# A change to a kernel

A Trainium2 kernel in raw Bass. Each change is traced through the code before it is run; then its result is given, and at the end why.

## The inputs

From the reference program:

~~~python
kernel_name = 'mk_seq_preln_d1_jaxref_r8_221f88'
~~~

The reference program's inputs, by name, type and shape:

~~~text
L0_attn_x: float32 [4, 1024, 128]
L0_attn_dn_g: float32 [128]
L0_attn_dn_b: float32 [128]
L0_attn_gates_w: float32 [128, 384]
L0_attn_gates_b: float32 [384]
L0_attn_lr_w: float32 [128, 1]
L0_attn_lr_b: float32 [1]
L0_attn_out_w: float32 [128, 128]
L0_attn_out_b: float32 [128]
L0_attn_mn_g: float32 [128]
L0_attn_mn_b: float32 [128]
L0_attn_w1: float32 [128, 128]
L0_attn_b1: float32 [128]
L0_attn_w2: float32 [128, 128]
L0_attn_b2: float32 [128]
L0_ffn_gate_w: float32 [8, 128]
L0_ffn_expert_w: float32 [8, 128, 128]
~~~

## The kernel

This version passes the check below. Parts that the changes do not touch are left out, as marked.

~~~python
from contextlib import ExitStack
import concourse.bass as bass
from concourse import mybir
P = 128
Q = 32
EPS = 1e-5
ALU = mybir.AluOpType
ACT = mybir.ActivationFunctionType
AX_X = mybir.AxisListType.X
F32 = mybir.dt.float32
def delta_block_kernel(
    nc: bass.Bass,
    x: bass.AP, dn_g: bass.AP, dn_b: bass.AP, gates_w: bass.AP, gates_b: bass.AP,
    lr_w: bass.AP, lr_b: bass.AP, out_w: bass.AP, out_b: bass.AP,
    mn_g: bass.AP, mn_b: bass.AP, w1: bass.AP, b1: bass.AP, w2: bass.AP, b2: bass.AP,
    gate_w: bass.AP, expert_w: bass.AP,
    out: bass.AP,
):
    NS, L, C = x.shape
    E, F, _ = expert_w.shape
    T = L // P
    NIT = T // 2
    NB = P // Q
    TN = T * NS
    KVW = 2 * C + 1
    EH = E // 2
    SET = 2 * NB
    ADDS = 3
    assert C == P and F == P and NS == 4 and TN == Q and E == 8 and T % 2 == 0
    x_v = x.rearrange("n (t p) c -> p t n c", p=P)
    out_v = out.rearrange("n (t p) c -> p t n c", p=P)
    with ExitStack() as ctx:
        def sb(name, shape):
            return ctx.enter_context(nc.sbuf_tensor(name, shape, F32))
        def sem(name):
            return ctx.enter_context(nc.semaphore(name))
        def pair(name):
            return [sem(f"{name}{s}") for s in range(2)]
        def each(name):
            return [sem(f"{name}{n}") for n in range(NS)]
        ps = ctx.enter_context(nc.psum_tensor("ps", [P, 8, 512], F32))
        def tiles(bank, width=P):
            return ps[:, bank, 0:NS * width].rearrange("p (n c) -> p n c", n=NS)
# ... lines 44 to 65 left out
        kv_all = sb("kv_all", [P, T, NS * 2 * C])
        g_all = sb("g_all", [P, T, NS * P])
        lr_all = sb("lr_all", [P, TN])
        gd_all = sb("gd_all", [P, Q, TN])
        lt = sb("lt", [P, Q, Q])
        xi = sb("xi", [P, Q, Q])
        prod = sb("prod", [P, Q * Q])
        dT_all = sb("dT_all", [P, Q, TN])
        d_all = sb("d_all", [P, Q, TN])
        st = [sb(f"st{s}", [P, NS, 6]) for s in range(2)]
        mv = [sb(f"mv{s}", [P, NS, 2]) for s in range(2)]
# ... lines 77 to 82 left out
        kv = [sb(f"kv{s}", [P, NS, 2 * C]) for s in range(2)]
        sq = sb("sq", [P, NS, C])
        ss = [sb(f"ss{s}", [P, NS]) for s in range(2)]
        sn = [sb(f"sn{s}", [P, NS]) for s in range(2)]
        rn = [sb(f"rn{s}", [P, NS]) for s in range(2)]
        kT = [sb(f"kT{s}", [P, NS * P]) for s in range(2)]
        gg = [sb(f"gg{s}", [P, NS, P]) for s in range(2)]
        kvs = [sb(f"kvs{s}", [P, NS, 2 * C]) for s in range(2)]
        gs = [sb(f"gs{s}", [P, NS, P]) for s in range(2)]
        lrs = [sb(f"lrs{s}", [P, NS]) for s in range(2)]
        tt = [sb(f"tt{s}", [P, NS, P]) for s in range(2)]
        da = [sb(f"da{s}", [P, NS, 2 * Q]) for s in range(2)]
        yT = [sb(f"yT{s}", [P, NS, Q]) for s in range(2)]
        y64 = [sb(f"y64{s}", [2 * Q, NS, 2 * Q]) for s in range(2)]
        wT = [sb(f"wT{s}", [P, NS, P]) for s in range(2)]
        uu = sb("uu", [P, NS, 2 * C])
        sm = sb("sm", [P, NS, 2 * C])
        mT = sb("mT", [P, NS * C])
        mw = sb("mw", [P, NS * C])
# ... lines 102 to 108 left out
        hid = wT
        zT = tt
        mx = [sb(f"mx{s}", [P, NS]) for s in range(2)]
        eq = [sb(f"eq{s}", [P, NS, E]) for s in range(2)]
        m2 = [sb(f"m2{s}", [P, NS]) for s in range(2)]
        oh = [sb(f"oh{s}", [P, NS, E]) for s in range(2)]
        ea, ed, es = [[t[:, :, :].rearrange("p a b -> p (a b)")[:, b * EH * F:(b + 1) * EH * F].rearrange("p (e f) -> p e f", e=EH)
                       for b in range(2)] for t in (gd_all, lt, xi)]
        x_loaded, x_rest, e_loaded = pair("x_loaded"), sem("x_rest"), sem("e_loaded")
        kvw_loaded, w_loaded = sem("kvw_loaded"), sem("w_loaded")
        id_zero, id_ready, consts_ready = sem("id_zero"), sem("id_ready"), sem("consts_ready")
        bqB_ready, wqT_mm, wqT_ready = sem("bqB_ready"), sem("wqT_mm"), sem("wqT_ready")
        stats_done, mv_done, var_done, ab_done = sem("stats_done"), sem("mv_done"), sem("var_done"), sem("ab_done")
        sd_done, rr_done, nb_done, h_done = sem("sd_done"), sem("rr_done"), sem("nb_done"), pair("h_done")
        xh_ready, xT_mm, xnT_ready, xnT_kept = sem("xh_ready"), pair("xT_mm"), sem("xnT_ready"), pair("xnT_kept")
        kv_mm, kv_ready, lr_ready = pair("kv_mm"), pair("kv_ready"), sem("lr_ready")
        ss_done, sn_done, rn_done, k_ready, kv_kept = (sem("ss_done"), sem("sn_done"), pair("rn_done"),
                                                       sem("k_ready"), pair("kv_kept"))
        kT_mm, kT_ready, g_mm, g_ready, g_kept, gd_done = (pair("kT_mm"), sem("kT_ready"), pair("g_mm"),
                                                           sem("g_ready"), pair("g_kept"), pair("gd_done"))
        xi_ready, lt_done, elim, dT_done, d_done = (sem("xi_ready"), sem("lt_done"), sem("elim"), sem("dT_done"),
                                                    sem("d_done"))
        ewT_mm, ewT_ready, gwT_ready = sem("ewT_mm"), sem("ewT_ready"), sem("gwT_ready")
        kvs_loaded, gs_loaded, blocks_set = pair("kvs_loaded"), pair("gs_loaded"), sem("blocks_set")
        ya_mm, yb_mm, ya_ready, yb_ready = sem("ya_mm"), sem("yb_mm"), sem("ya_ready"), sem("yb_ready")
        za_mm, zb_mm, za_ready, zb_ready = pair("za_mm"), pair("zb_mm"), sem("za_ready"), sem("zb_ready")
        y64_mm, y64_ready, t12_mm, t12_ready = pair("y64_mm"), sem("y64_ready"), pair("t12_mm"), sem("t12_ready")
        wT_mm, wT_ready = pair("wT_mm"), sem("wT_ready")
        u_mm, u_ready, lru_ready, sm_ready = each("u_mm"), each("u_ready"), each("lru_ready"), each("sm_ready")
        sm_mm = [pair(f"sm_mm{n}_") for n in range(NS)]
        fold_mm, fold_out, cb_ready = sem("fold_mm"), sem("fold_out"), sem("cb_ready")
        xns_loaded, dl_mm, hcb_ready, h2_ready = pair("xns_loaded"), pair("dl_mm"), sem("hcb_ready"), pair("h2_ready")
        tn_ready, tT_mm, tT_ready, xb_ready = sem("tn_ready"), pair("tT_mm"), sem("tT_ready"), pair("xb_ready")
        hid_mm, hid_ready, out_mm, x1_ready = pair("hid_mm"), sem("hid_ready"), pair("out_mm"), pair("x1_ready")
        z_ready, zT_mm, zT_ready, ewI_ready = sem("z_ready"), pair("zT_mm"), sem("zT_ready"), sem("ewI_ready")
        gate_mm, oh_step, oh_ready = sem("gate_mm"), pair("oh_step"), sem("oh_ready")
        ea_mm, ed_mm, ea_done, ed_done, sum_done = (pair("ea_mm"), pair("ed_mm"), pair("ea_done"), pair("ed_done"),
                                                     pair("sum_done"))
        add_step, stored = pair("add_step"), sem("stored")
        dve_passed, pe_passed = sem("dve_passed"), sem("pe_passed")
        block = ctx.enter_context(nc.Block())
        def earlier(eng, semaphore, value):
            if not isinstance(value, int) or value > 0:
                eng.wait_ge(semaphore, value)
        def norms(i, s, second):
            return T + 2 * (2 * i + s) + second
        def after(i, s):
            return (i, 1) if s == 0 else (i + 1, 0)
        def two_ahead(eng, first, body):
            first()
            body(0, 0, True, True)
            body(0, 1, True, True)
            with eng.Fori(1, NIT - 1) as i:
                body(i, 0, True, True)
                body(i, 1, True, True)
            body(NIT - 1, 0, False, True)
            body(NIT - 1, 1, False, False)
        def in_turn(eng, body):
            body(0, 0)
            body(0, 1)
            with eng.Fori(1, NIT) as i:
                body(i, 0)
                body(i, 1)
        @block.sync
        def _(sp):
            sp.dma_start(x_all[:, 0], x_v[:, 0]).then_inc(x_loaded[0], 16)
            for dst, src in ((dng, dn_g.unsqueeze(1)), (dnb, dn_b.unsqueeze(1)), (wkvl[:, 0:2 * C], gates_w[:, C:3 * C]),
                             (wkvl[:, 2 * C:KVW], lr_w), (bkv[:, :], gates_b[C:3 * C].partition_broadcast(P)),
                             (lrb[:, :], lr_b.partition_broadcast(P))):
                sp.dma_start(dst, src).then_inc(kvw_loaded, 16)
            for t in range(1, T):
                sp.dma_start(x_all[:, t], x_v[:, t]).then_inc(x_loaded[1] if t == 1 else x_rest, 16)
            for dst, src in ((b2s[:, :], b2.partition_broadcast(P)), (wq[:, :], gates_w[:, 0:C]), (wo[:, :], out_w),
                             (w1s[:, :], w1), (w2s[:, :], w2), (bo[:, :], out_b.partition_broadcast(P)),
# ... lines 183 to 187 left out
            def keep_xn(i, s):
                sp.wait_ge(x_loaded[0], 16)
                sp.wait_ge(xnT_ready, 2 * i + s + 1)
                sp.dma_start(xnT_all[:, 2 * i + s, :], xnT[s][:, :]).then_inc(xnT_kept[s], 16)
            def keep_kv(i, s):
                sp.wait_ge(x_loaded[0], 16)
                sp.wait_ge(k_ready, 2 * i + s + 1)
                sp.dma_start(kv_all[:, 2 * i + s, :], kv[s][:, :, :].rearrange("p n c -> p (n c)")).then_inc(kv_kept[s], 16)
            def keep_g(i, s):
                sp.wait_ge(x_loaded[0], 16)
                sp.wait_ge(g_ready, 2 * i + s + 1)
                sp.dma_start(g_all[:, 2 * i + s, :], gg[s][:, :, :].rearrange("p n c -> p (n c)")).then_inc(g_kept[s], 16)
            def first1():
                keep_xn(0, 0)
                keep_xn(0, 1)
            def body1(i, s, ahead2, ahead1):
                nxt = after(i, s)
                keep_kv(i, s)
                if ahead2:
                    keep_xn(i + 1, s)
                keep_g(i, s)
            two_ahead(sp, first1, body1)
            for s in range(2):
                sp.wait_ge(kv_kept[s], 16 * NIT)
                sp.wait_ge(g_kept[s], 16 * NIT)
                sp.wait_ge(xnT_kept[s], 16 * NIT)
            def stage2(i, s):
                sp.wait_ge(x_loaded[0], 16)
                earlier(sp, sm_mm[NS - 1][s], i)
                earlier(sp, y64_mm[s], i)
                sp.dma_start(gs[s][:, :, :].rearrange("p n c -> p (n c)"), g_all[:, 2 * i + s, :]).then_inc(gs_loaded[s], 16)
                sp.dma_start(kvs[s][:, :, :].rearrange("p n c -> p (n c)"), kv_all[:, 2 * i + s, :]).then_inc(kvs_loaded[s], 16)
            in_turn(sp, stage2)
            def stage3(i, s):
                sp.wait_ge(x_loaded[0], 16)
                earlier(sp, dl_mm[s], i)
                sp.dma_start(xns[s][:, :, :].rearrange("p n c -> p (n c)"), xnT_all[:, 2 * i + s, :]).then_inc(xns_loaded[s], 16)
            def store(i, s):
                sp.wait_ge(x_loaded[0], 16)
                for b in range(2):
                    sp.wait_ge(add_step[b], ADDS * (4 * i + 2 * s + 2))
                sp.dma_start(out_v[:, 2 * i + s], x_all[:, 2 * i + s]).then_inc(stored, 16)
# ... lines 230 to 242 left out
            sp.wait_ge(stored, 16 * T)
        @block.gpsimd
        def _(pool):
            nc.gpsimd.memset(ident[:], 0.0).then_inc(id_zero, 1)
            nc.gpsimd.memset(xi[:], 0.0).then_inc(id_zero, 1)
            pool.wait_ge(id_zero, 2)
            nc.gpsimd.affine_select(out=ident[:], in_=ident[:], compare_op=ALU.not_equal, fill=1.0, base=0,
                                    pattern=[[-1, P]], channel_multiplier=1).then_inc(id_ready, 1)
            nc.gpsimd.affine_select(out=xi[:], in_=xi[:], compare_op=ALU.not_equal, fill=1.0, base=0,
                                    pattern=[[1, Q], [-1, Q]], channel_multiplier=0).then_inc(xi_ready, 1)
            for e in range(E):
                nc.gpsimd.memset(desc[:, e:e + 1], float(E - e)).then_inc(consts_ready, 1)
            for s in range(2):
                nc.gpsimd.memset(tt[s][:], 0.0).then_inc(consts_ready, 1)
                nc.gpsimd.memset(da[s][:], 0.0).then_inc(consts_ready, 1)
            pool.wait_ge(xi_ready, 1)
            pool.wait_ge(consts_ready, E + 4)
            pool.wait_ge(w_loaded, 16 * 10)
            b2B = b2s[:, :].unsqueeze(1).broadcast_to([P, NS, C])
            def diagonals(i, s):
                pool.wait_ge(g_ready, 2 * i + s + 1)
                for b in range(NB):
                    r = slice(Q * b, Q * b + Q)
                    nc.gpsimd.tensor_copy(
                        gd_all[r, :, bass.ds((2 * i + s) * NS, NS)].rearrange("p c n -> p n c"),
                        gg[s][r, :, Q * b:Q * b + Q]).then_inc(gd_done[s], 1)
                    pool.wait_ge(gd_done[s], NB * i + b + 1)
            def plus_b2(i, s):
                pool.wait_ge(h_done[s], i + 1)
                nc.gpsimd.tensor_tensor(x_all[:, 2 * i + s], x_all[:, 2 * i + s], b2B, ALU.add)
            def both(i, s):
                diagonals(i, s)
                plus_b2(i, s)
            both(0, 0)
            both(0, 1)
            with pool.Fori(1, NIT - 1) as i:
                both(i, 0)
                both(i, 1)
            both(NIT - 1, 0)
            plus_b2(NIT - 1, 1)
            pool.wait_ge(ewT_ready, 1)
            nc.gpsimd.tensor_tensor(ewT[:], ewT[:], ident[:, :].unsqueeze(1).broadcast_to([P, E, F]), ALU.add).then_inc(ewI_ready, 1)
            pool.wait_ge(dT_done, 1)
            pool.wait_ge(d_done, 1)
            def blocks(i, s):
                earlier(pool, wT_mm[s], i)
                earlier(pool, t12_mm[s], i)
                earlier(pool, sm_mm[NS - 1][s], i)
                at = bass.ds((2 * i + s) * NS, NS)
                for b in range(NB):
                    r = slice(Q * b, Q * b + Q)
                    nc.gpsimd.tensor_copy(tt[s][r, :, Q * b:Q * b + Q],
                                          dT_all[r, :, at].rearrange("p r n -> p n r")).then_inc(blocks_set, 1)
                    pool.wait_ge(blocks_set, SET * (2 * i + s) + 2 * b + 1)
                    if b < 3:
                        nc.gpsimd.tensor_copy(da[s][r, :, Q * (b % 2):Q * (b % 2) + Q],
                                              d_all[r, :, at].rearrange("p r n -> p n r")).then_inc(blocks_set, 1)
                        pool.wait_ge(blocks_set, SET * (2 * i + s) + 2 * b + 2)
                nc.gpsimd.tensor_copy(lrs[s][:, :], lr_all[:, at]).then_inc(blocks_set, 1)
                pool.wait_ge(blocks_set, SET * (2 * i + s + 1))
            in_turn(pool, blocks)
            pool.wait_ge(cb_ready, 1)
            def hcb_(i, s):
                nc.gpsimd.tensor_tensor(h_all[:, 2 * i + s], h_all[:, 2 * i + s], cb[:], ALU.add).then_inc(hcb_ready, 1)
            def xb_(i, s):
                pool.wait_ge(h2_ready[s], i + 1)
                nc.gpsimd.tensor_tensor(x_all[:, 2 * i + s], x_all[:, 2 * i + s], h_all[:, 2 * i + s], ALU.add).then_inc(xb_ready[s], 1)
            def total(i, s, n):
                b, k = n % 2, 4 * i + 2 * s + n // 2
                pool.wait_ge(sum_done[b], k + 1)
                nc.gpsimd.tensor_tensor(es[b][:, 0:2], es[b][:, 0:2], es[b][:, 2:4], ALU.add).then_inc(add_step[b], 1)
                pool.wait_ge(add_step[b], ADDS * k + 1)
                nc.gpsimd.tensor_tensor(es[b][:, 0], es[b][:, 0], es[b][:, 1], ALU.add).then_inc(add_step[b], 1)
                pool.wait_ge(add_step[b], ADDS * k + 2)
                nc.gpsimd.tensor_tensor(x_all[:, 2 * i + s, n], es[b][:, 0], x_all[:, 2 * i + s, n], ALU.add).then_inc(add_step[b], 1)
            def first3():
                hcb_(0, 0)
                xb_(0, 0)
                hcb_(0, 1)
                xb_(0, 1)
            def body3(i, s, ahead2, ahead1):
                nxt = after(i, s)
                if ahead2:
                    hcb_(i + 1, s)
                    xb_(i + 1, s)
# ... lines 328 to 333 left out
        def _(act):
            def roots1(i, s):
                act.wait_ge(ab_done, 2 * i + s + 1)
                nc.scalar.activation(sd[s][:], ab[s][:], ACT.Sqrt).then_inc(sd_done, 1)
            def h1(i, s):
                act.wait_ge(nb_done, 2 * i + s + 1)
                for n in range(NS):
                    last = nc.scalar.activation(h_all[:, 2 * i + s, n], x_all[:, 2 * i + s, n], ACT.Identity,
                                                bias=nb[s][:, n:n + 1], scale=rr[s][:, 0, n:n + 1])
                last.then_inc(h_done[s], 1)
            def xn1(i, s):
                act.wait_ge(xT_mm[s], i + 1)
                earlier(act, kv_mm[s], NS * i)
                earlier(act, xnT_kept[s], 16 * i)
                nc.scalar.activation(xnT[s][:], ps[:, 0, :], ACT.Identity, bias=dnb, scale=dng).then_inc(xnT_ready, 1)
            def norms1(i, s):
                earlier(act, rn_done[s], i)
                for n in range(NS):
                    act.wait_ge(kv_ready[s], NS * i + n + 1)
                    last = nc.scalar.activation(sq[:, n], kv[s][:, n, 0:C], ACT.Square, accum_out=ss[s][:, n:n + 1])
                last.then_inc(ss_done, 1)
                act.wait_ge(ss_done, 2 * i + s + 1)
                nc.scalar.activation(sn[s][:], ss[s][:], ACT.Sqrt).then_inc(sn_done, 1)
            def kT1(i, s):
                act.wait_ge(kT_mm[s], i + 1)
                earlier(act, g_mm[s], i)
                nc.scalar.copy(kT[s][:], ps[:, 5, :]).then_inc(kT_ready, 1)
            def gram1(i, s):
                act.wait_ge(g_mm[s], i + 1)
                earlier(act, g_kept[s], 16 * i)
                earlier(act, gd_done[s], NB * i)
                nc.scalar.copy(gg[s][:].rearrange("p n c -> p (n c)"), ps[:, 6, :]).then_inc(g_ready, 1)
            def first1():
                roots1(0, 0)
                act.wait_ge(kvw_loaded, 16 * 6)
                xn1(0, 0)
                roots1(0, 1)
                h1(0, 0)
                xn1(0, 1)
                norms1(0, 0)
            def body1(i, s, ahead2, ahead1):
                nxt = after(i, s)
                if ahead2:
# ... lines 377 to 392 left out
            act.wait_ge(wqT_mm, 1)
            nc.scalar.copy(wqT[:], ps[:, 0, 0:C])
            nc.scalar.copy(gwT[:], ps[:, 0, C:C + E]).then_inc(wqT_ready, 1)
            act.wait_ge(ewT_mm, 2)
            for q in range(2):
                last = nc.scalar.copy(ewT[:, EH * q:EH * q + EH, :].rearrange("p e f -> p (e f)"), ps[:, 1 + q, :])
            last.then_inc(ewT_ready, 1)
            def ya(i, s):
                act.wait_ge(ya_mm, 2 * i + s + 1)
                earlier(act, za_mm[s], i)
                nc.scalar.copy(yT[s][0:Q], ps[0:Q, 0, 0:NS * Q]).then_inc(ya_ready, 1)
            def za(i, s):
                act.wait_ge(za_mm[s], i + 1)
                nc.scalar.mul(tt[s][0:Q, :, Q:2 * Q], ps[0:Q, 0, NS * Q:2 * NS * Q].rearrange("p (n c) -> p n c", n=NS), -1.0)
                nc.scalar.mul(da[s][Q:2 * Q, :, 0:Q], ps[Q:2 * Q, 0, 2 * NS * Q:3 * NS * Q].rearrange("p (n c) -> p n c", n=NS),
                              -1.0).then_inc(za_ready, 1)
            def y64_(i, s):
                act.wait_ge(y64_mm[s], i + 1)
                earlier(act, t12_mm[s], i)
                nc.scalar.copy(y64[s][:], ps[0:2 * Q, 2, 0:2 * NS * Q]).then_inc(y64_ready, 1)
            def wT_(i, s):
                act.wait_ge(wT_mm[s], i + 1)
                earlier(act, u_mm[NS - 1], 2 * i)
                nc.scalar.mul(wT[s][:], ps[:, 5, :], -1.0).then_inc(wT_ready, 1)
            def u_(i, s, n):
                act.wait_ge(u_mm[n], 2 * i + s + 1)
                earlier(act, sm_mm[n][1 - s], i + s)
                nc.scalar.copy(uu[:, n, 0:C], tiles(3 + n % 2)[:, n]).then_inc(u_ready[n], 1)
            def first2():
                ya(0, 0)
                za(0, 0)
                y64_(0, 0)
                wT_(0, 0)
            def body2(i, s, ahead2, ahead1):
                u_(i, s, 0)
                u_(i, s, 1)
                if ahead1:
                    ya(*after(i, s))
                u_(i, s, 2)
                u_(i, s, 3)
                if ahead1:
                    za(*after(i, s))
                    y64_(*after(i, s))
                    wT_(*after(i, s))
            two_ahead(act, first2, body2)
            act.wait_ge(fold_mm, 1)
            nc.scalar.copy(mT[:], ps[:, 0, :]).then_inc(fold_out, 1)
            act.wait_ge(fold_mm, 2)
            nc.scalar.copy(mw[:], ps[:, 1, :]).then_inc(fold_out, 1)
            act.wait_ge(fold_mm, 3)
            nc.scalar.copy(gn[:].rearrange("p n c -> p (n c)"), ps[:, 2, :]).then_inc(fold_out, 1)
            def root(i, s, second):
                act.wait_ge(var_done, norms(i, s, second) + 1)
                nc.scalar.activation(sd[s][:, 0], ab[s][:, 0], ACT.Sqrt).then_inc(sd_done, 1)
            def tT_(i, s):
                act.wait_ge(tT_mm[s], i + 1)
                earlier(act, hid_mm[s], i)
                nc.scalar.activation(tT[s][:].rearrange("p n c -> p (n c)"), ps[:, 1, :], ACT.Identity, bias=mnb,
                                     scale=mng).then_inc(tT_ready, 1)
            def hid_(i, s):
                act.wait_ge(hid_mm[s], i + 1)
                earlier(act, out_mm[s], i)
                nc.scalar.activation(hid[s][:].rearrange("p n c -> p (n c)"), ps[:, 2, :], ACT.Relu,
                                     bias=b1c).then_inc(hid_ready, 1)
            def zT_(i, s):
                act.wait_ge(zT_mm[s], i + 1)
                nc.scalar.copy(zT[s][:].rearrange("p n c -> p (n c)"), ps[:, 1, :]).then_inc(zT_ready, 1)
            def zs_(i, s):
                earlier(act, zT_mm[s], i)
                act.wait_ge(nb_done, T + 2 * i + s + 1)
                for n in range(NS):
                    last = nc.scalar.activation(zv[s][:, n], x_all[:, 2 * i + s, n], ACT.Identity, bias=nb[s][:, n:n + 1],
                                                scale=rr[s][:, 0, n:n + 1])
                last.then_inc(z_ready, 1)
# ... lines 467 to 475 left out
            def first3():
# ... lines 477 to 489 left out
                mask(0, 0, 2)
            def body3(i, s, ahead2, ahead1):
                nxt = after(i, s)
                if ahead2:
# ... lines 494 to 513 left out
        def _(dve):
            bkvB = bkv[:, :]
            nc.vector.memset(sm[:], 0.0).then_inc(sm_ready[0], 1)
            def norm_a(s, k, src):
# ... lines 518 to 525 left out
                dve.wait_ge(mv_done, k + 1)
                nc.vector.tensor_scalar(ab[s][:, 0], mv[s][:, :, 1], EPS, None, ALU.add).then_inc(var_done, 1)
            def stats1(i, s):
                norm_a(s, 2 * i + s, lambda n: x_all[:, 2 * i + s, n])
                dve.wait_ge(var_done, 2 * i + s + 1)
                nc.vector.scalar_tensor_tensor(ab[s][:, 1], ab[s][:, 0], EPS, mv[s][:, :, 1], ALU.mult,
                                               ALU.add).then_inc(ab_done, 1)
# ... lines 533 to 560 left out
            def first1():
                dve.wait_ge(x_loaded[0], 16)
                stats1(0, 0)
                scale1(0, 0)
                dve.wait_ge(x_loaded[1], 16)
                stats1(0, 1)
                scale1(0, 1)
                dve.wait_ge(x_rest, 16 * (T - 2))
                dve.wait_ge(kvw_loaded, 16 * 6)
            def body1(i, s, ahead2, ahead1):
                nxt = after(i, s)
                kv1(i, s)
# ... lines 573 to 580 left out
            for s in range(2):
                dve.wait_ge(gd_done[s], NB * NIT)
            nc.vector.transpose(lt[:].rearrange("p c r -> p (c r)"), gd_all[:].rearrange("p c t -> p (c t)")).then_inc(lt_done, 1)
            dve.wait_ge(lt_done, 1)
# ... lines 585 to 594 left out
            dve.wait_ge(elim, 2 * (Q - 1))
            nc.vector.transpose(dT_all[:].rearrange("p r t -> p (r t)"), xi[:].rearrange("p r c -> p (r c)")).then_inc(dT_done, 1)
            nc.vector.transpose(d_all[:], xi[:].rearrange("p r c -> p c r")).then_inc(d_done, 1)
            def yb(i, s):
                dve.wait_ge(yb_mm, 2 * i + s + 1)
                earlier(dve, zb_mm[s], i)
                nc.vector.tensor_copy(yT[s][2 * Q:3 * Q].rearrange("p n c -> p (n c)"),
                                      ps[2 * Q:3 * Q, 1, 0:NS * Q]).then_inc(yb_ready, 1)
            def zb(i, s):
                dve.wait_ge(zb_mm[s], i + 1)
                nc.vector.tensor_scalar(tt[s][2 * Q:3 * Q, :, 3 * Q:4 * Q],
                                        ps[2 * Q:3 * Q, 1, NS * Q:2 * NS * Q].rearrange("p (n c) -> p n c", n=NS), -1.0, None,
                                        ALU.mult).then_inc(zb_ready, 1)
            def t12(i, s):
                dve.wait_ge(t12_mm[s], i + 1)
                nc.vector.tensor_scalar(tt[s][0:2 * Q, :, 2 * Q:4 * Q],
                                        ps[0:2 * Q, 2, 2 * NS * Q:4 * NS * Q].rearrange("p (n c) -> p n c", n=NS), -1.0, None,
                                        ALU.mult).then_inc(t12_ready, 1)
            def lru(i, s, n):
                dve.wait_ge(u_ready[n], 2 * i + s + 1)
                nc.vector.tensor_scalar(uu[:, n, C:2 * C], uu[:, n, 0:C], lrs[s][:, n:n + 1], None,
                                        ALU.mult).then_inc(lru_ready[n], 1)
            def add_sm(i, s, n):
                dve.wait_ge(sm_mm[n][s], i + 1)
                nc.vector.tensor_tensor(sm[:, n], ps[:, 6 + n % 2, 0:2 * C], sm[:, n], ALU.add).then_inc(sm_ready[n], 1)
            def first2():
                yb(0, 0)
                zb(0, 0)
                t12(0, 0)
            def body2(i, s, ahead2, ahead1):
                lru(i, s, 0)
                lru(i, s, 1)
                if ahead1:
                    yb(*after(i, s))
                lru(i, s, 2)
                lru(i, s, 3)
                if ahead1:
                    zb(*after(i, s))
                for n in range(NS):
                    add_sm(i, s, n)
                if ahead1:
                    t12(*after(i, s))
            two_ahead(dve, first2, body2)
            dve.wait_ge(fold_mm, 4)
            nc.vector.tensor_tensor(cb[:], tiles(3), bo[:, :].unsqueeze(1).broadcast_to([P, NS, C]), ALU.add).then_inc(cb_ready, 1)
            def inverse_root(s, k):
                dve.wait_ge(sd_done, k + 1)
                nc.vector.reciprocal(rr[s][:, 0], sd[s][:, 0]).then_inc(rr_done, 1)
                dve.wait_ge(rr_done, k + 1)
            def resid(i, s):
                dve.wait_ge(dl_mm[s], i + 1)
                dve.wait_ge(hcb_ready, 2 * i + s + 1)
                nc.vector.tensor_tensor(h_all[:, 2 * i + s], tiles(0), h_all[:, 2 * i + s], ALU.add).then_inc(h2_ready[s], 1)
                dve.wait_ge(h2_ready[s], i + 1)
                dve.sem_inc(dve_passed, 1)
                norm_a(s, norms(i, s, 0), lambda n: h_all[:, 2 * i + s, n])
            def tn_(i, s):
                inverse_root(s, norms(i, s, 0))
                earlier(dve, tT_mm[s], i)
                for n in range(NS):
                    last = nc.vector.tensor_scalar(tnv[s][:, n], h_all[:, 2 * i + s, n], mv[s][:, n, 0:1], rr[s][:, 0, n:n + 1],
                                                   ALU.subtract, ALU.mult)
                last.then_inc(tn_ready, 1)
            def mlp_out(i, s):
                dve.wait_ge(out_mm[s], i + 1)
                dve.wait_ge(xb_ready[s], i + 1)
                nc.vector.tensor_tensor(x_all[:, 2 * i + s], tiles(2), x_all[:, 2 * i + s], ALU.add).then_inc(x1_ready[s], 1)
                dve.wait_ge(x1_ready[s], i + 1)
                dve.sem_inc(dve_passed, 1)
                norm_a(s, norms(i, s, 1), lambda n: x_all[:, 2 * i + s, n])
            def zscale(i, s):
                inverse_root(s, norms(i, s, 1))
                nc.vector.scalar_tensor_tensor(nb[s][:], mv[s][:, :, 0], -1.0, rr[s][:, 0], ALU.mult,
                                               ALU.mult).then_inc(nb_done, 1)
            def choose(i, s):
                def link(ins, k):
                    ins.then_inc(oh_step[s], 1)
                    dve.wait_ge(oh_step[s], 4 * i + k)
# ... lines 673 to 680 left out
            def mask(i, s, n):
                b, k = n % 2, 4 * i + 2 * s + n // 2
                dve.wait_ge(oh_ready, 2 * i + s + 1)
                dve.wait_ge(ed_mm[b], k + 1)
                earlier(dve, sum_done[b], k)
                nc.vector.tensor_tensor(ed[b], ps[:, 5 + 2 * b, :].rearrange("p (e f) -> p e f", e=EH),
                                        oh[s][:, n, EH:E].unsqueeze(2).broadcast_to([P, EH, F]), ALU.mult).then_inc(ed_done[b], 1)
            def join(i, s, n):
                b, k = n % 2, 4 * i + 2 * s + n // 2
                dve.wait_ge(ed_done[b], k + 1)
                dve.wait_ge(ea_done[b], k + 1)
                earlier(dve, add_step[b], ADDS * k)
                nc.vector.tensor_tensor(es[b], ed[b], ea[b], ALU.add).then_inc(sum_done[b], 1)
            def first3():
# ... lines 695 to 704 left out
                join(0, 0, 0)
            def body3(i, s, ahead2, ahead1):
                nxt = after(i, s)
                if ahead2:
# ... lines 709 to 725 left out
                if ahead1:
                    join(*nxt, 0)
            dve.wait_ge(consts_ready, E + 4)
            two_ahead(dve, first3, body3)
        @block.tensor
        def _(pe):
            pe.wait_ge(id_ready, 1)
            pe.wait_ge(kvw_loaded, 16 * 6)
            def four(bank, lhsT, rhs, ready, step=1):
                for n in range(NS):
                    last = nc.tensor.matmul(tiles(bank)[:, n], lhsT(n), rhs(n), start=True, stop=True)
                last.then_inc(ready, step)
            def turn(bank, src, ready):
                for n in range(NS):
                    last = nc.tensor.transpose(tiles(bank)[:, n], src(n), ident[:])
                last.then_inc(ready, 1)
            def xT1(i, s):
                pe.wait_ge(xh_ready, 2 * i + s + 1)
                earlier(pe, xnT_ready, 2 * i + s)
                turn(0, lambda n: xh[s][:, n], xT_mm[s])
            def kvm1(i, s):
                pe.wait_ge(xnT_ready, 2 * i + s + 1)
                earlier(pe, lr_ready, 2 * i + s)
                for n in range(NS):
                    nc.tensor.matmul(ps[:, 1 + n, 0:KVW], xnT[s][:, n * P:n * P + P], wkvl[:], start=True,
                                     stop=True).then_inc(kv_mm[s], 1)
            def kT1(i, s):
                pe.wait_ge(k_ready, 2 * i + s + 1)
                earlier(pe, kT_ready, 2 * i + s)
                turn(5, lambda n: kv[s][:, n, 0:C], kT_mm[s])
            def gram1(i, s):
                pe.wait_ge(kT_ready, 2 * i + s + 1)
                earlier(pe, g_ready, 2 * i + s)
                four(6, lambda n: kT[s][:, n * P:n * P + P], lambda n: kT[s][:, n * P:n * P + P], g_mm[s])
            def first1():
                xT1(0, 0)
                kvm1(0, 0)
                xT1(0, 1)
            def body1(i, s, ahead2, ahead1):
                nxt = after(i, s)
                if ahead1:
                    kvm1(*nxt)
                kT1(i, s)
                if ahead2:
                    xT1(i + 1, s)
                gram1(i, s)
            two_ahead(pe, first1, body1)
            pe.wait_ge(xnT_ready, T)
            pe.wait_ge(lr_ready, T)
            pe.wait_ge(e_loaded, 32)
            pe.wait_ge(w_loaded, 16 * 10)
            nc.tensor.transpose(ps[:, 0, 0:C], wq[:], ident[:])
            nc.tensor.transpose(ps[:, 0, C:C + E], gw[:], ident[0:E, 0:E]).then_inc(wqT_mm, 1)
            for q in range(2):
                turn(1 + q, lambda n: ew[:, EH * q + n], ewT_mm)
            pe.wait_ge(wqT_ready, 1)
            pe.wait_ge(ewT_ready, 1)
            pe.wait_ge(kT_ready, T)
            pe.wait_ge(g_ready, T)
            def ya(i, s):
                pe.wait_ge(blocks_set, SET * (2 * i + s + 1))
                pe.wait_ge(gs_loaded[s], 16 * (i + 1))
                earlier(pe, za_ready, 2 * i + s)
                earlier(pe, zb_ready, 2 * i + s)
                pe.sem_inc(pe_passed, 1)
                for bank, lo, ready in ((0, 0, ya_mm), (1, 2 * Q, yb_mm)):
                    hi = lo + Q
                    for n in range(NS):
                        last = nc.tensor.matmul(ps[lo:lo + Q, bank, n * Q:n * Q + Q], gs[s][hi:hi + Q, n, lo:lo + Q],
                                                tt[s][hi:hi + Q, n, hi:hi + Q], start=True, stop=True)
                    last.then_inc(ready, 1)
            def za(i, s):
                pe.wait_ge(ya_ready, 2 * i + s + 1)
                pe.sem_inc(pe_passed, 1)
                for n in range(NS):
                    nc.tensor.matmul(ps[0:Q, 0, (NS + n) * Q:(NS + n + 1) * Q], da[s][0:Q, n, 0:Q], yT[s][0:Q, n],
                                     start=True, stop=True)
                for n in range(NS):
                    last = nc.tensor.matmul(ps[Q:2 * Q, 0, (2 * NS + n) * Q:(2 * NS + n + 1) * Q], yT[s][0:Q, n],
                                            da[s][0:Q, n, 0:Q], start=True, stop=True)
                last.then_inc(za_mm[s], 1)
                pe.wait_ge(yb_ready, 2 * i + s + 1)
                pe.sem_inc(pe_passed, 1)
                for n in range(NS):
                    last = nc.tensor.matmul(ps[2 * Q:3 * Q, 1, (NS + n) * Q:(NS + n + 1) * Q], da[s][2 * Q:3 * Q, n, 0:Q],
                                            yT[s][2 * Q:3 * Q, n], start=True, stop=True)
                last.then_inc(zb_mm[s], 1)
            def y64_(i, s):
                pe.wait_ge(zb_ready, 2 * i + s + 1)
                earlier(pe, t12_ready, 2 * i + s)
                pe.sem_inc(pe_passed, 1)
                for n in range(NS):
                    last = nc.tensor.matmul(ps[0:2 * Q, 2, 2 * n * Q:2 * (n + 1) * Q], gs[s][2 * Q:4 * Q, n, 0:2 * Q],
                                            tt[s][2 * Q:4 * Q, n, 2 * Q:4 * Q], start=True, stop=True)
                last.then_inc(y64_mm[s], 1)
            def t12(i, s):
                pe.wait_ge(y64_ready, 2 * i + s + 1)
                pe.wait_ge(za_ready, 2 * i + s + 1)
                pe.sem_inc(pe_passed, 1)
                for n in range(NS):
                    last = nc.tensor.matmul(ps[0:2 * Q, 2, 2 * (NS + n) * Q:2 * (NS + n + 1) * Q], da[s][0:2 * Q, n, :],
                                            y64[s][:, n], start=True, stop=True)
                last.then_inc(t12_mm[s], 1)
            def uw(i, s):
                pe.wait_ge(t12_ready, 2 * i + s + 1)
                pe.wait_ge(kvs_loaded[s], 16 * (i + 1))
                earlier(pe, u_ready[2], 2 * i + s)
                earlier(pe, u_ready[3], 2 * i + s)
                for n in range(NS):
                    nc.tensor.matmul(tiles(3 + n % 2)[:, n], tt[s][:, n], kvs[s][:, n, C:2 * C], start=n < 2, stop=False,
                                     skip_group_check=True)
                earlier(pe, wT_ready, 2 * i + s)
                four(5, lambda n: kvs[s][:, n, 0:C], lambda n: tt[s][:, n], wT_mm[s])
            def u_(i, s, n):
                if n == 0:
                    pe.wait_ge(wT_ready, 2 * i + s + 1)
                if n >= 2:
                    pe.wait_ge(u_ready[n - 2], 2 * i + s + 1)
                earlier(pe, sm_ready[n], 2 * i + s + (1 if n == 0 else 0))
                nc.tensor.matmul(tiles(3 + n % 2)[:, n], wT[s][:, n], sm[:, n, 0:C], start=False, stop=True,
                                 skip_group_check=True).then_inc(u_mm[n], 1)
            def sm_(i, s, n):
                pe.wait_ge(lru_ready[n], 2 * i + s + 1)
                if n >= 2:
                    pe.wait_ge(sm_ready[n - 2], 2 * i + s + (2 if n == 2 else 1))
                nc.tensor.matmul(ps[:, 6 + n % 2, 0:2 * C], kvs[s][:, n, 0:C], uu[:, n], start=True,
                                 stop=True).then_inc(sm_mm[n][s], 1)
            def first2():
                ya(0, 0)
                za(0, 0)
                y64_(0, 0)
                t12(0, 0)
                uw(0, 0)
                pe.wait_ge(sm_ready[0], 1)
            def body2(i, s, ahead2, ahead1):
                nxt = after(i, s)
                u_(i, s, 0)
                u_(i, s, 1)
                if ahead1:
                    ya(*nxt)
                u_(i, s, 2)
                u_(i, s, 3)
                if ahead1:
                    za(*nxt)
                sm_(i, s, 0)
                sm_(i, s, 1)
                if ahead1:
                    y64_(*nxt)
                sm_(i, s, 2)
                sm_(i, s, 3)
                if ahead1:
                    t12(*nxt)
                    uw(*nxt)
            two_ahead(pe, first2, body2)
            for n in range(NS):
                pe.wait_ge(sm_ready[n], T + (1 if n == 0 else 0))
            turn(0, lambda n: sm[:, n, C:2 * C], fold_mm)
            pe.wait_ge(fold_out, 1)
            four(1, lambda n: mT[:, n * C:n * C + C], lambda n: wo[:], fold_mm)
            pe.wait_ge(fold_out, 2)
            nc.tensor.matmul(ps[:, 2, :], wqT[:], mw[:], start=True, stop=True).then_inc(fold_mm, 1)
            pe.wait_ge(bqB_ready, 1)
# ... lines 888 to 890 left out
            def delta(i, s):
                pe.wait_ge(xns_loaded[s], 16 * (i + 1))
                earlier(pe, h2_ready[1 - s], i + s)
                four(0, lambda n: xns[s][:, n], lambda n: gn[:, n], dl_mm[s])
            def tT_(i, s):
                pe.wait_ge(tn_ready, 2 * i + s + 1)
                earlier(pe, zT_ready, 2 * i + s)
                turn(1, lambda n: tnv[s][:, n], tT_mm[s])
            def hid_(i, s):
                pe.wait_ge(tT_ready, 2 * i + s + 1)
                earlier(pe, x1_ready[1 - s], i + s)
                nc.tensor.matmul(ps[:, 2, :], w1s[:], tT[s][:].rearrange("p n c -> p (n c)"), start=True,
                                 stop=True).then_inc(hid_mm[s], 1)
            def out_(i, s):
                pe.wait_ge(hid_ready, 2 * i + s + 1)
                four(2, lambda n: hid[s][:, n], lambda n: w2s[:], out_mm[s])
            def zT_(i, s):
                pe.wait_ge(z_ready, 2 * i + s + 1)
                pe.wait_ge(tT_ready, 2 * i + s + 1)
                turn(1, lambda n: zv[s][:, n], zT_mm[s])
            def gate(i, s):
                pe.wait_ge(zT_ready, 2 * i + s + 1)
                earlier(pe, oh_ready, 2 * i + s)
                for n in range(NS):
                    last = nc.tensor.matmul(ps[:, 3, n * E:n * E + E], zT[s][:, n], gwT[:], start=True, stop=True)
                last.then_inc(gate_mm, 1)
            def experts(i, s, n):
                b, k = n % 2, 4 * i + 2 * s + n // 2
                for half, bank, used, ready in ((0, 4 + 2 * b, ea_done, ea_mm), (1, 5 + 2 * b, ed_done, ed_mm)):
                    earlier(pe, used[b], k)
                    nc.tensor.matmul(ps[:, bank, :], zT[s][:, n],
                                     ewT[:, EH * half:EH * half + EH, :].rearrange("p e f -> p (e f)"), start=True,
                                     stop=True).then_inc(ready[b], 1)
            def first3():
                delta(0, 0)
                tT_(0, 0)
                hid_(0, 0)
                delta(0, 1)
                out_(0, 0)
                zT_(0, 0)
            def body3(i, s, ahead2, ahead1):
                nxt = after(i, s)
                if ahead1:
# ... lines 934 to 949 left out
_INS = ["x", "dn_g", "dn_b", "gates_w", "gates_b", "lr_w", "lr_b", "out_w", "out_b", "mn_g", "mn_b", "w1", "b1", "w2", "b2"]
def kernel(**inputs):
# ... lines 952 to 957 left out
    for name in [f"L0_attn_{n}" for n in _INS] + ["L0_ffn_gate_w", "L0_ffn_expert_w"]:
        a = _np.ascontiguousarray(inputs[name])
        arrays[f"in_{name}_dram"] = a
        args.append(nc.dram_tensor(f"in_{name}_dram", a.shape, _mybir.dt.from_np(a.dtype), kind="ExternalInput").ap())
    shape = inputs["L0_attn_x"].shape
    args.append(nc.dram_tensor("out_dram", shape, _mybir.dt.float32, kind="ExternalOutput").ap())
# ... lines 964 to 967 left out
~~~

## The check

Each version is built for the chip and then run in the instruction-level simulator with its race detector on. The run must end, and the outputs must be finite and agree with the reference within bounds. A version can fail by a data race, a semaphore race, a deadlock, NaN or inf, wrong values, a read of memory that it has not written, or a refusal by the build. The simulator fills memory that was never written with NaN and refuses most reads of bytes that still belong to an earlier tile.

## Change 1, to the kernel above

~~~diff
--- before.py
+++ after.py
@@ -24,7 +24,6 @@
     TN = T * NS
     KVW = 2 * C + 1
     EH = E // 2
-    SET = 2 * NB
     ADDS = 3
     assert C == P and F == P and NS == 4 and TN == Q and E == 8 and T % 2 == 0
     x_v = x.rearrange("n (t p) c -> p t n c", p=P)
@@ -89,7 +88,6 @@
         gg = [sb(f"gg{s}", [P, NS, P]) for s in range(2)]
         kvs = [sb(f"kvs{s}", [P, NS, 2 * C]) for s in range(2)]
         gs = [sb(f"gs{s}", [P, NS, P]) for s in range(2)]
-        lrs = [sb(f"lrs{s}", [P, NS]) for s in range(2)]
         tt = [sb(f"tt{s}", [P, NS, P]) for s in range(2)]
         da = [sb(f"da{s}", [P, NS, 2 * Q]) for s in range(2)]
         yT = [sb(f"yT{s}", [P, NS, Q]) for s in range(2)]
@@ -129,7 +127,8 @@
         xi_ready, lt_done, elim, dT_done, d_done = (sem("xi_ready"), sem("lt_done"), sem("elim"), sem("dT_done"),
                                                     sem("d_done"))
         ewT_mm, ewT_ready, gwT_ready = sem("ewT_mm"), sem("ewT_ready"), sem("gwT_ready")
-        kvs_loaded, gs_loaded, blocks_set = pair("kvs_loaded"), pair("gs_loaded"), sem("blocks_set")
+        kvs_loaded, gs_loaded = pair("kvs_loaded"), pair("gs_loaded")
+        tt_set, da_set = sem("tt_set"), sem("da_set")
         ya_mm, yb_mm, ya_ready, yb_ready = sem("ya_mm"), sem("yb_mm"), sem("ya_ready"), sem("yb_ready")
         za_mm, zb_mm, za_ready, zb_ready = pair("za_mm"), pair("zb_mm"), sem("za_ready"), sem("zb_ready")
         y64_mm, y64_ready, t12_mm, t12_ready = pair("y64_mm"), sem("y64_ready"), pair("t12_mm"), sem("t12_ready")
@@ -211,13 +210,25 @@
                 sp.wait_ge(kv_kept[s], 16 * NIT)
                 sp.wait_ge(g_kept[s], 16 * NIT)
                 sp.wait_ge(xnT_kept[s], 16 * NIT)
-            def stage2(i, s):
+            def stage_g(i, s):
+                sp.wait_ge(x_loaded[0], 16)
+                earlier(sp, y64_mm[s], i)
+                sp.dma_start(gs[s][:, :, :].rearrange("p n c -> p (n c)"), g_all[:, 2 * i + s, :]).then_inc(gs_loaded[s], 16)
+            def stage_kv(i, s):
                 sp.wait_ge(x_loaded[0], 16)
                 earlier(sp, sm_mm[NS - 1][s], i)
-                earlier(sp, y64_mm[s], i)
-                sp.dma_start(gs[s][:, :, :].rearrange("p n c -> p (n c)"), g_all[:, 2 * i + s, :]).then_inc(gs_loaded[s], 16)
                 sp.dma_start(kvs[s][:, :, :].rearrange("p n c -> p (n c)"), kv_all[:, 2 * i + s, :]).then_inc(kvs_loaded[s], 16)
-            in_turn(sp, stage2)
+            def first2():
+                stage_g(0, 0)
+                stage_kv(0, 0)
+                stage_g(0, 1)
+                stage_kv(0, 1)
+            def body2(i, s, ahead2, ahead1):
+                nxt = after(i, s)
+                if ahead2:
+                    stage_g(i + 1, s)
+                    stage_kv(i + 1, s)
+            two_ahead(sp, first2, body2)
             def stage3(i, s):
                 sp.wait_ge(x_loaded[0], 16)
                 earlier(sp, dl_mm[s], i)
@@ -282,25 +293,6 @@
             plus_b2(NIT - 1, 1)
             pool.wait_ge(ewT_ready, 1)
             nc.gpsimd.tensor_tensor(ewT[:], ewT[:], ident[:, :].unsqueeze(1).broadcast_to([P, E, F]), ALU.add).then_inc(ewI_ready, 1)
-            pool.wait_ge(dT_done, 1)
-            pool.wait_ge(d_done, 1)
-            def blocks(i, s):
-                earlier(pool, wT_mm[s], i)
-                earlier(pool, t12_mm[s], i)
-                earlier(pool, sm_mm[NS - 1][s], i)
-                at = bass.ds((2 * i + s) * NS, NS)
-                for b in range(NB):
-                    r = slice(Q * b, Q * b + Q)
-                    nc.gpsimd.tensor_copy(tt[s][r, :, Q * b:Q * b + Q],
-                                          dT_all[r, :, at].rearrange("p r n -> p n r")).then_inc(blocks_set, 1)
-                    pool.wait_ge(blocks_set, SET * (2 * i + s) + 2 * b + 1)
-                    if b < 3:
-                        nc.gpsimd.tensor_copy(da[s][r, :, Q * (b % 2):Q * (b % 2) + Q],
-                                              d_all[r, :, at].rearrange("p r n -> p n r")).then_inc(blocks_set, 1)
-                        pool.wait_ge(blocks_set, SET * (2 * i + s) + 2 * b + 2)
-                nc.gpsimd.tensor_copy(lrs[s][:, :], lr_all[:, at]).then_inc(blocks_set, 1)
-                pool.wait_ge(blocks_set, SET * (2 * i + s + 1))
-            in_turn(pool, blocks)
             pool.wait_ge(cb_ready, 1)
             def hcb_(i, s):
                 nc.gpsimd.tensor_tensor(h_all[:, 2 * i + s], h_all[:, 2 * i + s], cb[:], ALU.add).then_inc(hcb_ready, 1)
@@ -418,22 +410,40 @@
                 act.wait_ge(u_mm[n], 2 * i + s + 1)
                 earlier(act, sm_mm[n][1 - s], i + s)
                 nc.scalar.copy(uu[:, n, 0:C], tiles(3 + n % 2)[:, n]).then_inc(u_ready[n], 1)
+            def tt_(i, s):
+                earlier(act, wT_mm[s], i)
+                for b in range(NB):
+                    r = slice(Q * b, Q * b + Q)
+                    last = nc.scalar.copy(tt[s][r, :, Q * b:Q * b + Q],
+                                          dT_all[r, :, bass.ds((2 * i + s) * NS, NS)].rearrange("p r n -> p n r"))
+                last.then_inc(tt_set, 1)
+            act.wait_ge(dT_done, 1)
+            act.wait_ge(consts_ready, E + 4)
             def first2():
+                tt_(0, 0)
                 ya(0, 0)
                 za(0, 0)
                 y64_(0, 0)
+                tt_(0, 1)
+                ya(0, 1)
                 wT_(0, 0)
+                u_(0, 0, 0)
             def body2(i, s, ahead2, ahead1):
-                u_(i, s, 0)
+                nxt = after(i, s)
                 u_(i, s, 1)
                 if ahead1:
-                    ya(*after(i, s))
+                    za(*nxt)
                 u_(i, s, 2)
+                if ahead1:
+                    y64_(*nxt)
+                if ahead2:
+                    tt_(i + 1, s)
                 u_(i, s, 3)
-                if ahead1:
-                    za(*after(i, s))
-                    y64_(*after(i, s))
-                    wT_(*after(i, s))
+                if ahead2:
+                    ya(i + 1, s)
+                if ahead1:
+                    wT_(*nxt)
+                    u_(*nxt, 0)
             two_ahead(act, first2, body2)
             act.wait_ge(fold_mm, 1)
             nc.scalar.copy(mT[:], ps[:, 0, :]).then_inc(fold_out, 1)
@@ -612,28 +622,45 @@
                                         ALU.mult).then_inc(t12_ready, 1)
             def lru(i, s, n):
                 dve.wait_ge(u_ready[n], 2 * i + s + 1)
-                nc.vector.tensor_scalar(uu[:, n, C:2 * C], uu[:, n, 0:C], lrs[s][:, n:n + 1], None,
+                nc.vector.tensor_scalar(uu[:, n, C:2 * C], uu[:, n, 0:C], lr_all[:, bass.ds((2 * i + s) * NS + n, 1)], None,
                                         ALU.mult).then_inc(lru_ready[n], 1)
             def add_sm(i, s, n):
                 dve.wait_ge(sm_mm[n][s], i + 1)
                 nc.vector.tensor_tensor(sm[:, n], ps[:, 6 + n % 2, 0:2 * C], sm[:, n], ALU.add).then_inc(sm_ready[n], 1)
+            def da_(i, s):
+                earlier(dve, t12_mm[s], i)
+                at = bass.ds((2 * i + s) * NS, NS)
+                for b in range(NB - 1):
+                    r = slice(Q * b, Q * b + Q)
+                    last = nc.vector.tensor_copy(da[s][r, :, Q * (b % 2):Q * (b % 2) + Q], d_all[r, :, at].rearrange("p r n -> p n r"))
+                last.then_inc(da_set, 1)
+            dve.wait_ge(d_done, 1)
+            dve.wait_ge(consts_ready, E + 4)
             def first2():
+                da_(0, 0)
                 yb(0, 0)
                 zb(0, 0)
                 t12(0, 0)
+                da_(0, 1)
+                yb(0, 1)
+                zb(0, 1)
             def body2(i, s, ahead2, ahead1):
+                nxt = after(i, s)
                 lru(i, s, 0)
                 lru(i, s, 1)
-                if ahead1:
-                    yb(*after(i, s))
                 lru(i, s, 2)
+                add_sm(i, s, 0)
+                if ahead1:
+                    t12(*nxt)
                 lru(i, s, 3)
-                if ahead1:
-                    zb(*after(i, s))
-                for n in range(NS):
-                    add_sm(i, s, n)
-                if ahead1:
-                    t12(*after(i, s))
+                add_sm(i, s, 1)
+                if ahead2:
+                    da_(i + 1, s)
+                    yb(i + 1, s)
+                add_sm(i, s, 2)
+                if ahead2:
+                    zb(i + 1, s)
+                add_sm(i, s, 3)
             two_ahead(dve, first2, body2)
             dve.wait_ge(fold_mm, 4)
             nc.vector.tensor_tensor(cb[:], tiles(3), bo[:, :].unsqueeze(1).broadcast_to([P, NS, C]), ALU.add).then_inc(cb_ready, 1)
@@ -783,7 +810,7 @@
             pe.wait_ge(kT_ready, T)
             pe.wait_ge(g_ready, T)
             def ya(i, s):
-                pe.wait_ge(blocks_set, SET * (2 * i + s + 1))
+                pe.wait_ge(tt_set, 2 * i + s + 1)
                 pe.wait_ge(gs_loaded[s], 16 * (i + 1))
                 earlier(pe, za_ready, 2 * i + s)
                 earlier(pe, zb_ready, 2 * i + s)
@@ -796,6 +823,7 @@
                     last.then_inc(ready, 1)
             def za(i, s):
                 pe.wait_ge(ya_ready, 2 * i + s + 1)
+                pe.wait_ge(da_set, 2 * i + s + 1)
                 pe.sem_inc(pe_passed, 1)
                 for n in range(NS):
                     nc.tensor.matmul(ps[0:Q, 0, (NS + n) * Q:(NS + n + 1) * Q], da[s][0:Q, n, 0:Q], yT[s][0:Q, n],
@@ -826,7 +854,7 @@
                     last = nc.tensor.matmul(ps[0:2 * Q, 2, 2 * (NS + n) * Q:2 * (NS + n + 1) * Q], da[s][0:2 * Q, n, :],
                                             y64[s][:, n], start=True, stop=True)
                 last.then_inc(t12_mm[s], 1)
-            def uw(i, s):
+            def uv(i, s):
                 pe.wait_ge(t12_ready, 2 * i + s + 1)
                 pe.wait_ge(kvs_loaded[s], 16 * (i + 1))
                 earlier(pe, u_ready[2], 2 * i + s)
@@ -834,6 +862,9 @@
                 for n in range(NS):
                     nc.tensor.matmul(tiles(3 + n % 2)[:, n], tt[s][:, n], kvs[s][:, n, C:2 * C], start=n < 2, stop=False,
                                      skip_group_check=True)
+            def wT_(i, s):
+                pe.wait_ge(t12_ready, 2 * i + s + 1)
+                pe.wait_ge(kvs_loaded[s], 16 * (i + 1))
                 earlier(pe, wT_ready, 2 * i + s)
                 four(5, lambda n: kvs[s][:, n, 0:C], lambda n: tt[s][:, n], wT_mm[s])
             def u_(i, s, n):
@@ -855,27 +886,40 @@
                 za(0, 0)
                 y64_(0, 0)
                 t12(0, 0)
-                uw(0, 0)
+                ya(0, 1)
+                uv(0, 0)
+                wT_(0, 0)
+                za(0, 1)
                 pe.wait_ge(sm_ready[0], 1)
+                u_(0, 0, 0)
+                u_(0, 0, 1)
+                y64_(0, 1)
+                u_(0, 0, 2)
+                u_(0, 0, 3)
+                sm_(0, 0, 0)
             def body2(i, s, ahead2, ahead1):
                 nxt = after(i, s)
-                u_(i, s, 0)
-                u_(i, s, 1)
-                if ahead1:
-                    ya(*nxt)
-                u_(i, s, 2)
-                u_(i, s, 3)
-                if ahead1:
-                    za(*nxt)
-                sm_(i, s, 0)
                 sm_(i, s, 1)
                 if ahead1:
-                    y64_(*nxt)
+                    t12(*nxt)
                 sm_(i, s, 2)
+                if ahead2:
+                    ya(i + 1, s)
+                if ahead1:
+                    uv(*nxt)
+                    wT_(*nxt)
+                if ahead2:
+                    za(i + 1, s)
                 sm_(i, s, 3)
                 if ahead1:
-                    t12(*nxt)
-                    uw(*nxt)
+                    u_(*nxt, 0)
+                    u_(*nxt, 1)
+                if ahead2:
+                    y64_(i + 1, s)
+                if ahead1:
+                    u_(*nxt, 2)
+                    u_(*nxt, 3)
+                    sm_(*nxt, 0)
             two_ahead(pe, first2, body2)
             for n in range(NS):
                 pe.wait_ge(sm_ready[n], T + (1 if n == 0 else 0))
~~~

### Trace

1. Hunks in order.
- `SET` and `lrs` go; `blocks_set` is replaced by `tt_set` and `da_set`.
- SP: `stage2` splits into `stage_g` (gs, waits `y64_mm`) and `stage_kv` (kvs, waits `sm_mm[3]`), run by `two_ahead`.
- Pool: `blocks` goes, with its waits on `dT_done`, `d_done`, `wT_mm`, `t12_mm`, `sm_mm`.
- ACT: `tt_` copies the diagonal blocks of tt from `dT_all`; order changes.
- DVE: `da_` copies da from `d_all`; `lru` reads `lr_all` directly; order changes.
- PE: `ya` waits `tt_set`, `za` waits `da_set`; `uw` splits into `uv` (banks 3, 4) and `wT_` (bank 5); the pipeline is one step deeper.

2. Sizes and coverage. TN == 32 and NS == 4 give T = 8, NIT = 4. With step k = 2i+s, `two_ahead` runs bodies k = 0..7; ahead2 holds for k = 0..5, ahead1 for k = 0..6. SP's `first2` loads k = 0, 1 and its bodies load 2..7, so all eight are loaded. `tt_`, `da_`, `ya`, `za`, `y64_` reach k = 7 by the same flags; `t12`, `uv`, `wT_` and `u_` for k+1 reach 7 under ahead1.

3. Do the new copies read initialized data? ACT runs `act.wait_ge(dT_done, 1)` and DVE `dve.wait_ge(d_done, 1)`, both before `first2`. Pool's zero memsets of tt and da are covered by `wait_ge(consts_ready, E + 4)` on each writer, and PE inherits that through `tt_set` and `da_set`. Blocks: `da_` with b = 0, 1, 2 writes partitions 0-31 columns 0-31, 32-63 columns 32-63, 64-95 columns 0-31, as the removed copies did. The four tt blocks match as well. `last.then_inc` stands for four copies in `tt_` and three in `da_`: ACT and DVE are strict FIFO queues by the Trainium skill (TensorE: Matmul & The Clock Gate), the same form `h1` uses.

4. Can `tt_(i, s)` overwrite a tt still read? `earlier(act, wT_mm[s], i)`: the i-1 readers are `ya`, `y64_`, `uv`, `wT_`, in that PE order, and the increment sits on the last of `wT_`. The skill says matmuls complete in program order, so every read is over. ACT's `za` writes tt columns 32-63 after that wait on the same engine. DVE's `zb` and `t12` write tt only after `zb_mm[s]` or `t12_mm[s]` of the new trip, which PE issues after the old `wT_`. Closed.

5. da: `earlier(dve, t12_mm[s], i)` follows both readers, `za` and `t12`, of trip i-1. ACT's `za` also writes da[32:64, columns 0-31], disjoint from `da_`; its write follows ACT's own wait for `wT_mm[s]`, which lies after `t12` on PE. No overlap remains.

6. `lr_all` in `lru`: is the write ordered before it? The writer is in left-out lines, but PE executes `pe.wait_ge(lr_ready, T)` before stage 2 and DVE reaches `lru` through `u_ready`, so anything `lr_ready` covers is ordered. Index `(2 * i + s) * NS + n` equals column n of the old slice. The operand is `[P, 1]` fp32 in SBUF at partition 0, a legal pointer scalar. It has a register offset inside the Fori; the Trainium skill does not say that such a scalar is refused. This stays a small residual.

7. SP trips. `stage_g(i+1, s)` waits `y64_mm[s]` ≥ i+1, after both readers `ya` and `y64_` of trip i. `stage_kv(i+1, s)` waits `sm_mm[3][s]` ≥ i+1, after `uv`, `wT_` and all four `sm_`. Each slot has its own semaphore with one DMA in flight: load i+1 waits on a PE result that itself waited `16 * (i + 1)`. Does SP's order block? PE body(0) needs g(2), which follows only the initial loads; body(1) needs g(3), which follows kv(2), waiting on sm(0,3) in body(0). No cycle.

8. Startup by hand. PE: ya0, za0, y64_0, t12_0, ya1, uv0, wT0, za1, u00, u01, y64_1, u02, u03, sm00. ACT: tt0, ya0, za0, y64_0, tt1, ya1, wT0, u00. DVE: da0, yb0, zb0, t12_0, da1, yb1, zb1. ya1 needs tt_set 2, which follows ACT y64_0, already fed. za1 needs ya_ready 2, da_set 2 and yb_ready 2, all produced. u00 needs wT_ready 1; u02 needs u_ready[0] = 1, the last of ACT's `first2`; u03 needs ACT u01, first of body(0); sm00 needs lru00.

9. Body k. PE: sm(k,1), t12(k+1), sm(k,2), ya(k+2), uv(k+1), wT(k+1), za(k+2), sm(k,3), u(k+1,0), u(k+1,1), y64(k+2), u(k+1,2), u(k+1,3), sm(k+1,0).
- k = 0: t12(1) needs y64_ready 2, after ACT u01, za1, u02, all already issued on PE. sm02 needs sm_ready[0] = 2, from add(0,0), which follows only lru00..02.
- ya(2) needs tt_set 3; tt(2) waits wT_mm[0] ≥ 1, done. uv(1) needs t12_ready 2 and u_ready[3] 1; both sides are clear.
- za(2) needs ya_ready 3 and yb_ready 3; DVE reaches yb(2) after lru03, add01, da(2). sm03 needs sm_ready[1] ≥ 1.
- u10 needs wT_ready 2 from ACT wT(1), following ya(2). u12 needs u_ready[0] = 2, ACT u10, which waits sm_mm[0][0] ≥ 1.
- u13 needs u11 and add(0,3), fed by sm03.
A middle trip k = 3 shifts every count by 3. At k = 6 only the ahead1 parts remain, at k = 7 only sm71..sm73; nothing waits for step 8.

10. PSUM with the deeper pipeline. Bank 0 and 1: `ya(k)` waits `za_ready` ≥ k and `zb_ready` ≥ k; `za` waits `ya_ready` before bank 0 and `yb_ready` before bank 1. Bank 2: `y64_` waits `t12_ready` ≥ k, `t12` waits `y64_ready`. Bank 5: `wT_ready` ≥ k. Banks 3 and 4: `uv` waits `u_ready[2]` and `u_ready[3]`, and no matmul enters these banks between `uv` and `u_`, so the has_written bits set by the matmuls of `uv` hold. Bank 6: sm(k+1,0) has no `sm_ready` wait of its own against add(k,2). PE passed u(k+1,2) first, whose `earlier(pe, sm_ready[n], ...)` needs add(k,2). Bank 7 likewise through u(k+1,3).

11. Single buffers and old guards. `uu` half 0: ACT waits `sm_mm[n][1 - s]` ≥ i+s, the previous step's reader, and that followed `lru`. sm[:, n] is rewritten after `sm_mm[n][s]`, past `u_(k,n)`. wT: `u_mm[NS - 1]` ≥ 2i is met before ACT wT(k+1), since ACT has already run u(k,3). yT and y64 keep `za_mm`, `zb_mm`, `t12_mm`.

12. Pool without `blocks` goes to `cb_ready`, which follows fold_mm 4 and all of stage 2; its stage-3 buffers still wait on `h2_ready` and `sum_done`. zT (tt) is rewritten by ACT after PE's stage 3 transposes. Each new semaphore has one incrementing engine, so no wait can be met by another's increments. Parts of stage 3 (first3, body3) and kv1 are left out and unchanged.

13. Weighing. No failing access was found. The riskiest new access is sm(k+1,0) into bank 6 ahead of its old place; u(k+1,2)'s wait on `sm_ready[2]` closes it. The remaining doubt is the register-offset scalar of `lru`. The forecast is a pass.

Verdict before the run: it passes the check (chance of passing: 84 in 100).

### Result

The version passed the check.

## Why change 1 passed

A near version failed with a data race:

~~~text
RaceCondition: Single-core race (core 0)
WRITE(lrs0) without proper synchronization with prior op READ(lrs0) which is DVE instruction #291, but this WRITE is only synchronized with DVE instructions through #290.
Prior Instruction I-2231 : DVE TensorScalarPtr wait:S[u_ready2]>=1 out=[dt.float32@uu_set+640:[[1024, 128], [1, 128]]] in=[dt.float32@uu_set+512:[[1024, 128], [1, 128]], dt.float32@lrs0_set+2:[[4, 128], [1, 1]]] op0=AluOpType.mult reverse0=False op1=AluOpType.bypass reverse1=False apply_transpose=False is_tensor_scalar_addr=False is_scalar_tensor_tensor=False is_tensor_tensor_scan=False negate_second_output=False  update:S[lru_ready2]++1
[cut]
~~~

From that version to this one:

~~~diff
--- before.py
+++ after.py
@@ -89,5 +89,4 @@
         kvs = [sb(f"kvs{s}", [P, NS, 2 * C]) for s in range(2)]
         gs = [sb(f"gs{s}", [P, NS, P]) for s in range(2)]
-        lrs = [sb(f"lrs{s}", [P, NS]) for s in range(2)]
         tt = [sb(f"tt{s}", [P, NS, P]) for s in range(2)]
         da = [sb(f"da{s}", [P, NS, 2 * Q]) for s in range(2)]
@@ -623,7 +622,6 @@
                                         ALU.mult).then_inc(t12_ready, 1)
             def lru(i, s, n):
-                dve.wait_ge(da_set, 2 * i + s + 1)
                 dve.wait_ge(u_ready[n], 2 * i + s + 1)
-                nc.vector.tensor_scalar(uu[:, n, C:2 * C], uu[:, n, 0:C], lrs[s][:, n:n + 1], None,
+                nc.vector.tensor_scalar(uu[:, n, C:2 * C], uu[:, n, 0:C], lr_all[:, bass.ds((2 * i + s) * NS + n, 1)], None,
                                         ALU.mult).then_inc(lru_ready[n], 1)
             def add_sm(i, s, n):
@@ -635,6 +633,6 @@
                 for b in range(NB - 1):
                     r = slice(Q * b, Q * b + Q)
-                    nc.vector.tensor_copy(da[s][r, :, Q * (b % 2):Q * (b % 2) + Q], d_all[r, :, at].rearrange("p r n -> p n r"))
-                nc.vector.tensor_copy(lrs[s][:, :], lr_all[:, at]).then_inc(da_set, 1)
+                    last = nc.vector.tensor_copy(da[s][r, :, Q * (b % 2):Q * (b % 2) + Q], d_all[r, :, at].rearrange("p r n -> p n r"))
+                last.then_inc(da_set, 1)
             dve.wait_ge(d_done, 1)
             dve.wait_ge(consts_ready, E + 4)
~~~

The easiest place to break was the learning-rate operand of `lru`. The near version copied it in `da_` with `nc.vector.tensor_copy(lrs[s][:, :], lr_all[:, at])`. That write of slot 0 for the next trip stands in `body2` after `add_sm(i, s, 1)`. The only wait inside `da_` is `earlier(dve, t12_mm[s], i)`, which concerns PE's reads of `da`, not DVE's own reads of `lrs`.

The message names DVE #291, a TensorScalarPtr that waits on `u_ready2` ≥ 1 and reads `lrs0`: this is `lru(0, 0, 2)`. Its completion was covered only through #290, likely `lru(0, 0, 1)`, because `add_sm(0, 0, 1)` waits for `sm_mm[1][0]`, which PE raises after `lru_ready[1]`. So DVE order alone did not satisfy the detector. That rule comes from the message.

The kernel before the change had the same buffer, but Pool rewrote it after `earlier(pool, sm_mm[NS - 1][s], i)`, which follows all four `lru`.

Here `lr_all[:, bass.ds((2 * i + s) * NS + n, 1)]` is read in place. No printed stage 2 line writes `lr_all`, so no write remains to race with. What the near version would do on a chip was not run. The skill pages measure a stale same-engine read after a write, not this write after a read.

The trace in hindsight. The forecast was right. Step 6 covered the decisive operand: it takes the index and the first write, though it does not say that the in-place read leaves no rewrite. Steps 5 and 10 close the neighbouring risks in `da` and bank 6.

Step 9 is false in "A middle trip k = 3 shifts every count by 3": the counts of the per-slot semaphores go by i. The wait `wT_mm[0]` ≥ 1 of tt(2) becomes `wT_mm[1]` ≥ 2 for tt(5), and `sm_mm[0][0]` ≥ 1 of u10 becomes `sm_mm[0][1]` ≥ 2. The order it traced still holds.

The result settles the doubt over the register-offset scalar for build and simulator. Who writes `lr_all`, and the last fold increment in step 12, rest on left-out lines.

To carry over. When a per-slot copy moves onto the engine that also reads that slot, check for a semaphore that covers the last read before the next trip's write; the detector here did not accept the engine's own order.
